# A change to a kernel

A Trainium2 kernel in raw Bass. Each change is traced through the code before it is run; then its result is given, and at the end why.

## The kernel

This version passes the check below. Parts that the changes do not touch are left out, as marked.

~~~python
import math
from contextlib import ExitStack
import concourse.bass as bass
from concourse import mybir
F32 = mybir.dt.float32
F32R = mybir.dt.float32r
BF16 = mybir.dt.bfloat16
I32 = mybir.dt.int32
U32 = mybir.dt.uint32
ALU = mybir.AluOpType
ACT = mybir.ActivationFunctionType
AX = mybir.AxisListType
P = 128
D = 256
# ... lines 15 to 24 left out
E, TOPK, NGRP = 32, 2, 2
NE = E * NGRP
HID = 128
WCOL = KC * 2 * HID + D
HALF = E // 2
EPS = 1e-5
BIG = float(2.0 ** 100)
SLOTS = NGRP * TOPK
class When:
    def __init__(self, u, p, n, first, last, base=0):
        self.u, self.p, self.n, self.first, self.last, self.base = u, p, n, first, last, base
        assert base % n == 0
    def live(self, lag):
        return not isinstance(self.u, int) or self.first <= self.item(lag) < self.last
# ... lines 39 to 42 left out
    def among(self, lag, n):
        return isinstance(self.u, int) and self.item(lag) < self.first + n
# ... lines 45 to 52 left out
def at(number, n, first, last):
    return When(number // n, number % n, n, first, last)
# ... lines 55 to 58 left out
class Steps:
    def __init__(self, eng, sem, size, item):
        self.eng, self.sem, self.base, self.size, self.n = eng, sem, item * size, size, 0
# ... lines 62 to 65 left out
    def need(self, n=None):
        self.eng.wait_ge(self.sem, self.base + (self.n if n is None else n))
# ... lines 68 to 78 left out
def due(n, after, count):
    b, odd = divmod(n - after, 2)
    return b if not odd and 0 <= b < count else None
# ... lines 82 to 85 left out
def bank_before(n, name, nb):
    for use in range(use_of(n, name) - JBANKS, use_of(n, name) - 6 * len(EVEN + ODD), -JBANKS):
# ... lines 88 to 92 left out
        elif due(then, AFTER[prior], nb) is not None:
            return prior, due(then, AFTER[prior], nb) + 1
    return None
def decoder_layer(nc, xT, x, cT, mask, wq, wk, wv, wo, xwq, xbq, xwk, xbk, xwv, xbv, xwo, xbo,
                  r0, g0, u0, d0, r1, g1, u1, d1, out):
    NB = x.shape[0]
    N = NB * P
    TILES = NB * TOPK + E
    NT = NGRP * TILES
    PACK = 4
    SPARE = 4
    ROW = D + 16
    CODE, OWNER = D, D + 1
    x2_d = nc.dram_tensor("x2_d", (N, D), F32).ap()
    xs_d = [nc.dram_tensor(f"xs{g}_d", (TILES * P, ROW), F32).ap() for g in range(NGRP)]
    y_d = nc.dram_tensor("y_d", (SPARE * P + N * SLOTS, D), F32).ap()
    y_of_token = y_d[SPARE * P:SPARE * P + N * SLOTS, :].rearrange("(t s) d -> t (s d)", s=SLOTS)
    acc_d = nc.dram_tensor("acc_d", (N, D), F32).ap()
    keep = ExitStack()
    with keep:
        def tile(stack, name, shape, dt=F32):
            return stack.enter_context(nc.sbuf_tensor(name, shape, dt))
        def sem(name):
            return keep.enter_context(nc.semaphore(name))
        banks = [keep.enter_context(nc.psum_tensor(f"bank{i}", [P, 512], F32)) for i in range(8)]
        ident = tile(keep, "ident", [P, P])
        ones_b = tile(keep, "ones_b", [P, P], BF16)
        picked = tile(keep, "picked", [P, NE], BF16)
        weight = tile(keep, "weight", [P, NB, SLOTS])
        CHUNK = 8
        PLACES = 7 * CHUNK
        PIECES = 2 * KC + 1
        CHUNK_LOAD = 16 * PIECES
        moe_at = -(-nc.sbuf_base // 32) * 32
# ... lines 127 to 133 stand in the diff
            place = (group * E + first) % PLACES
            dst = moe[:, place:place + n, :]
            if piece < 2 * KC:
                k, j = divmod(piece, 2)
                eng.dma_start(dst[:, :, piece * HID:(piece + 1) * HID],
                              (gate, up)[j][first:first + n, k * P:(k + 1) * P, :].rearrange("e p h -> p e h")).then_inc(moe_in, 16)
            else:
                eng.dma_start(dst[:, :, KC * 2 * HID:WCOL],
                              down[first:first + n, :, :].rearrange("e p d -> p e d")).then_inc(moe_in, 16)
        def first_half(eng, half):
            if half:
                eng.wait_ge(moe_in, 2 * CHUNK_LOAD)
            for piece in range(PIECES):
                for c in (0, 1):
                    load_piece(eng, 0, half * HALF + c * CHUNK, CHUNK, piece)
        def tiles_with(b):
            return min(2 * (b + 1) + E, TILES)
        with ExitStack() as one:
# ... lines 152 to 159 left out
            assert nc.sbuf_base == moe_at + E * WCOL * 4
# ... lines 161 to 169 left out
            iota_e = sb("iota_e", [P, E])
            code = sb("code", [P, SLOTS])
# ... lines 172 to 198 left out
            top8, top8i = sb("top8", [P, NGRP, 8]), sb("top8i", [P, NGRP, 8], U32)
            below = sb("below", [P, NE + NGRP])
            soft = below
            soft_sum, soft_inv = sb("soft_sum", [P, NGRP]), sb("soft_inv", [P, NGRP])
            choice = [sb(f"choice{p}", [P, NGRP, TOPK]) for p in (0, 1)]
            hot = [sb(f"hot{p}", [P, NGRP, TOPK, E]) for p in (0, 1)]
            hot_b = sb("hot_b", [P, NGRP, E], BF16)
            rank_b = sb("rank_b", [P, SLOTS])
            place = [sb(f"place{p}", [P, SLOTS], I32) for p in (0, 1)]
            xrow = [sb(f"xrow{p}", [P, SLOTS, ROW]) for p in (0, 1)]
            blocks, first, beyond, rank_first, new_first = (
                sb(n, [P, NGRP, E]) for n in ("blocks", "first", "beyond", "rank_first", "new_first"))
            step_first, rows_of = new_first, beyond
            opened, free_block, same_group = (sb(n, [P, NGRP, 1 + E]) for n in ("opened", "free_block", "same_group"))
            opens = opened[:, :, 1:1 + E]
            SCORES, PV, JB = banks[0:4], banks[4], banks[5:8]
            HALVES = (slice(0, P // 2), slice(P // 2, P))
            ROWS = P // 4
            ALL = 4 * NB
# ... lines 218 to 229 left out
            placed = [sem(f"placed{p}") for p in (0, 1)]
# ... lines 231 to 237 left out
            yT_in, xyT_in = sem("yT_in"), sem("xyT_in")
            made = {n: sem(f"made_{n}") for n in AFTER}
            moved = {n: sem(f"moved_{n}") for n in AFTER}
            x1_ready, x1b_ready, x2_ready = sem("x1_ready"), sem("x1b_ready"), sem("x2_ready")
            xmask_ready = sem("xmask_ready")
            soft_ready = sem("soft_ready")
            hot_ready, place_ready, xrow_ready, owner_in = sem("hot_ready"), sem("place_ready"), sem("xrow_ready"), sem("owner_in")
            filled, open_step, first_ready, rows_of_ready = (
                sem(n) for n in ("filled", "open_step", "first_ready", "rows_of_ready"))
            inv_ready, xinv_ready = sem("inv_ready"), sem("xinv_ready")
            place_step, norm1_step, norm2_step, route_step, weigh_step = (
                sem(n) for n in ("place_step", "norm1_step", "norm2_step", "route_step", "weigh_step"))
            var_ready, rsqrt_ready = ([sem(f"{n}{w}") for w in (1, 2)] for n in ("var_ready", "rsqrt_ready"))
            W_IN = 12 * 16
# ... lines 252 to 258 stand in the diff
                n = i - FIRST_CLEAR + 1
                return min(8 * min(n, LEAD) + 2 * max(n - LEAD, 0), TILES)
            def clears_for(b):
                n = 0
                while clear_to(FIRST_CLEAR + n - 1) < tiles_with(b):
                    n += 1
                return n
            staged = [sem(f"staged{p}") for p in (0, 1)]
            split_first, split_high, split_low = sem("split_first"), sem("split_high"), sem("split_low")
            HIGH_DONE = [(split_first, 1), (split_high, 1), (split_high, 2), (split_high, 3)]
            LOW_DONE = [(split_first, 2), (split_first, 3), (split_low, 1), (split_low, 2)]
            split_weights = (wq_s, wk_s, wv_s, wo_s)
            xk_others, xk_ready = sem("xk_others"), sem("xk_ready")
            x_high, x_split, y_high, y_split = sem("x_high"), sem("x_split"), sem("y_high"), sem("y_split")
            def steps_of(double_step):
                for n in range(FROM, TO + 1):
                    double_step(n)
            def heads_of(m):
                return divmod(m, 2) if 0 <= m < 2 * NB else None
            def live(m):
                return 0 <= m < 2 * NB
            def job_of(n, name):
                return due(n, AFTER[name], NB)
# ... lines 282 to 310 left out
            def split_pair(n):
                pair, rest = divmod(n + 5, 4)
                return pair if not rest and 1 <= pair < NB // 2 else None
            with nc.Block() as block:
                @block.sync
                def _(sp):
# ... lines 317 to 332 left out
                    for k in range(KC):
                        for g, r in enumerate((r0, r1)):
                            sp.dma_start(router_s[:, k, g * E:(g + 1) * E], r[k * P:(k + 1) * P, :]).then_inc(weights_in, 16)
                    stage(2, wv)
                    stage(3, wo)
                    def double_step(n):
                        pair = split_pair(n + 3)
                        if pair is not None:
                            sp.wait_ge(x_split, pair)
                            load_pair(pair)
                        b = due(n, 1, NB)
                        if b is not None:
# ... lines 345 to 347 left out
                        b = due(n, 2, NB)
                        if b is not None:
                            wait(sp, moved["o1"], b)
                            sp.dma_start(x_s[:, :], x[bass.ds(b, 1), :, :].rearrange("o p n -> (o p) n")).then_inc(x_in, 16)
                        b = due(n, 3, NB)
                        if b is not None:
                            wait(sp, xmask_ready, b)
                            sp.dma_start(mask_s[:, :], mask[bass.ds(b, 1), :, :].rearrange("o p n -> (o p) n")).then_inc(mask_in, 16)
                        b = due(n, 9, NB)
                        if b is not None:
# ... lines 358 to 361 left out
                        if n == 2 * NB - 1:
                            sp.wait_ge(made["v1"], NB)
                            first_half(sp, 0)
                        if n == 2 * NB + 2:
                            sp.wait_ge(mixed, 2 * NB)
                            first_half(sp, 1)
                    def clear_blocks(i):
                        first, last = clear_to(i - 1), clear_to(i)
                        if first == last:
                            return
                        if i == FIRST_CLEAR:
                            sp.wait_ge(consts, 1)
                        wait(sp, cleared, CLEAR * (i - FIRST_CLEAR))
                        for xs in xs_d:
                            sp.dma_start(xs[first * P:last * P, :].rearrange("(n p) d -> p n d", p=P),
                                         blank[:, :, :].broadcast_to([P, last - first, ROW])).then_inc(cleared, 16)
                    steps_of(double_step)
# ... lines 379 to 389 stand in the diff
                        p = pair % 2
                        pool.wait_ge(x_high, pair + 1)
                        nc.gpsimd.tensor_tensor(xT_p[p][1][:, :, :, :], xT_s[:, :, :, :], xT_p[p][0][:, :, :, :].bitcast(F32), ALU.subtract).then_inc(x_split, 1)
                    nc.gpsimd.memset(blank[:, :, :], 0.0).then_inc(consts, 1)
                    nc.gpsimd.memset(ident[:, :], 0.0).then_inc(consts, 1)
                    nc.gpsimd.memset(ones_b[:, :], 1.0 / P).then_inc(consts, 1)
                    nc.gpsimd.memset(causal[:, :], 0.0).then_inc(consts, 1)
                    nc.gpsimd.memset(before_b[:, :], -1.0 / P).then_inc(consts, 1)
                    nc.gpsimd.memset(own8[:, :], 1.0).then_inc(consts, 1)
                    nc.gpsimd.iota(code[:, :], pattern=[[1, SLOTS]], base=SPARE * P, channel_multiplier=SLOTS,
                                   allow_small_or_imprecise_dtypes=True).then_inc(consts, 1)
                    nc.gpsimd.iota(iota_e[:, :], pattern=[[1, E]], base=0, channel_multiplier=0,
                                   allow_small_or_imprecise_dtypes=True).then_inc(consts, 1)
                    nc.gpsimd.memset(blocks[:, :, :], 0.0).then_inc(consts, 1)
                    nc.gpsimd.memset(first[:, :, :], 0.0).then_inc(consts, 1)
                    nc.gpsimd.memset(same_group[:, :, 0:1], 0.0).then_inc(consts, 1)
                    nc.gpsimd.memset(same_group[:, :, 1:1 + E], 1.0).then_inc(consts, 1)
# ... lines 407 to 417 left out
                    nc.gpsimd.affine_select(out=causal[:, :], in_=causal[:, :], compare_op=ALU.is_ge, fill=-BIG,
                                            base=0, pattern=[[-1, P]], channel_multiplier=1).then_inc(consts, 1)
                    nc.gpsimd.affine_select(out=before_b[:, :], in_=before_b[:, :], compare_op=ALU.is_ge, fill=0.0,
                                            base=0, pattern=[[-1, P]], channel_multiplier=1).then_inc(consts, 1)
                    nc.gpsimd.affine_select(out=own8[:, :], in_=own8[:, :], compare_op=ALU.is_ge, fill=0.0,
                                            base=0, pattern=[[-XD, XPC]], channel_multiplier=1).then_inc(consts, 1)
                    pool.wait_ge(consts, 24)
                    nc.gpsimd.affine_select(out=own8[:, :], in_=own8[:, :], compare_op=ALU.is_ge, fill=0.0,
                                            base=XD - 1, pattern=[[XD, XPC]], channel_multiplier=-1).then_inc(consts, 1)
                    pool.wait_ge(consts, 25)
                    nc.gpsimd.tensor_tensor(own_half[:, :], own8[:, 0:XHALF], own8[:, XHALF:XPC], ALU.add).then_inc(consts, 1)
                    pool.wait_ge(consts, 26)
                    nc.gpsimd.tensor_tensor(own_head[:, :], own_half[:, 0:2], own_half[:, 2:4], ALU.add).then_inc(consts, 1)
# ... lines 431 to 435 left out
                    def split_y(m):
                        b, g = heads_of(m)
                        c = slice(g * PH, (g + 1) * PH)
# ... lines 439 to 444 left out
                    def spread_keys(b):
                        keys = xkD[:, b % 2, :, :, :]
                        pool.wait_ge(moved["xk"], b + 1)
                        nc.gpsimd.tensor_tensor(keys[:, :, 1, :], keys[:, :, 0, :], spread(own_head[:, 1:2], 2, P).broadcast_to([P, KC, P]),
                                                ALU.mult).then_inc(xk_others, 1)
                        pool.wait_ge(xk_others, b + 1)
                        nc.gpsimd.tensor_tensor(keys[:, :, 0, :], keys[:, :, 0, :], spread(own_head[:, 0:1], 2, P).broadcast_to([P, KC, P]),
                                                ALU.mult).then_inc(xk_ready, 1)
# ... lines 453 to 455 left out
                    def open_blocks(b):
# ... lines 457 to 459 left out
                        steps.done(g.tensor_tensor(new_first[:, :, :], free_block[:, :, 0:E], blocks[:, :, :], ALU.subtract))
                        g.tensor_tensor(blocks[:, :, :], blocks[:, :, :], opens, ALU.add)
                        steps.need(1)
                        steps.done(g.tensor_tensor(step_first[:, :, :], new_first[:, :, :], first[:, :, :], ALU.subtract))
                        g.tensor_copy(opened[:, :, 0:1], free_block[:, :, E:1 + E])
                        steps.need(2)
                        steps.done(g.tensor_tensor(rows_of[:, :, :], beyond[:, :, :], step_first[:, :, :], ALU.mult))
                        steps.done(g.tensor_tensor(new_first[:, :, :], opens, step_first[:, :, :], ALU.mult))
                        steps.need(3)
                        g.tensor_tensor(rows_of[:, :, :], rank_first[:, :, :], rows_of[:, :, :], ALU.add).then_inc(rows_of_ready, 1)
                        steps.need(4)
                        g.tensor_tensor(first[:, :, :], first[:, :, :], new_first[:, :, :], ALU.add).then_inc(first_ready, 1)
                    def token_rows(b):
                        p = b % 2
                        wait(pool, placed[p], b // 2 * PLACED)
                        pool.wait_ge(x2_ready, b + 1)
                        nc.gpsimd.tensor_copy(xrow[p][:, :, 0:D], spread(x2[p][:, :], 1, SLOTS))
                        nc.gpsimd.tensor_scalar(xrow[p][:, :, CODE], code[:, :], float(b * P * SLOTS), None, ALU.add).then_inc(xrow_ready, 1)
                    def scatter(b, slots):
                        p = b % 2
                        if 0 in slots:
                            pool.wait_ge(xrow_ready, b + 1)
                            pool.wait_ge(place_ready, b + 1)
                            pool.wait_ge(owner_in, b + 1)
                            pool.wait_ge(cleared, CLEAR * clears_for(b))
                        for j in slots:
                            nc.gpsimd.indirect_dma_start(
                                xs_d[j // TOPK][:, :], bass.IndirectOffsetOnAxis(ap=place[p][:, j:j + 1].bitcast(U32), axis=0),
                                xrow[p][:, j, :], None).then_inc(placed[p], 16)
                    def double_step(n):
                        if live(n - 2):
                            split_y(n - 2)
                        b = due(n, 4, NB)
                        if b is not None:
                            spread_keys(b)
# ... lines 495 to 501 stand in the diff
                        if b is not None:
                            root(1, b)
                        b = due(n, 4, NB)
                        if b is not None:
# ... lines 506 to 512 stand in the diff
                        if b is not None:
                            root(0, b)
# ... lines 515 to 520 stand in the diff
                @block.tensor
                def _(pe):
                    def chunks(out_ap, lhs, rhs, n=KC):
                        for k in range(n):
                            last = nc.tensor.matmul(out_ap, lhs(k), rhs(k), start=(k == 0), stop=(k == n - 1))
                        return last
                    def split_chunks(out_ap, lhs, rhs, n):
                        todo = [(k, *hs) for k in range(n) for hs in PASSES]
                        for i, (k, a, b) in enumerate(todo):
                            last = nc.tensor.matmul(out_ap, lhs(a, k), rhs(b, k), start=(i == 0), stop=(i == len(todo) - 1))
                        return last
                    def free_bank(n, name):
                        prior = bank_before(n, name, NB)
                        if prior:
                            wait(pe, xyT_in if prior[0] == "xy" else moved[prior[0]], prior[1])
                    def job(n, name):
                        b = job_of(n, name)
                        if b is None:
# ... lines 539 to 612 left out
                    def cross_score(x):
# ... lines 614 to 618 left out
                        for r in range(4):
                            rows = slice(r * ROWS, (r + 1) * ROWS)
# ... lines 621 to 623 left out
                    def turn(n):
# ... lines 625 to 630 left out
                        for h in range(GH):
                            for side in (0, 1):
                                half = slice(side * P // 2, (side + 1) * P // 2)
# ... lines 634 to 636 left out
                    def cross_turn(n):
# ... lines 638 to 644 left out
                        for h in range(GH):
                            for side in (0, 1):
                                half = slice(side * P // 2, (side + 1) * P // 2)
# ... lines 648 to 711 left out
                def _(act):
# ... lines 713 to 748 left out
                    def move_qk(n, name):
                        b = job_of(n, name)
                        if b is None:
# ... lines 752 to 757 left out
                    def move_v(n, name):
                        b = job_of(n, name)
                        if b is not None:
# ... lines 761 to 763 left out
                    def owners(n):
                        b = due(n, 11, NB)
                        if b is None:
                            return
                        act.wait_ge(route_step, b * 6 + 6)
                        wait(act, placed[b % 2], b // 2 * PLACED)
                        nc.scalar.copy(xrow[b % 2][:, :, OWNER], choice[b % 2][:, :, :].rearrange("p g k -> p (g k)")).then_inc(owner_in, 1)
                    def soften(n):
                        b = due(n, AFTER["route"], NB)
                        if b is not None:
                            act.wait_ge(moved["route"], b + 1)
                            nc.scalar.activation(soft[:, :], below[:, :], ACT.Exp).then_inc(soft_ready, 1)
                    def move_xk(n):
                        b = job_of(n, "xk")
                        if b is None:
# ... lines 779 to 786 left out
                    def double_step(n):
# ... lines 788 to 801 left out
                        else:
# ... lines 803 to 809 left out
                            owners(n)
                        if n in (FROM, FROM + 1):
                            weight_high(nc.scalar.copy, act, n - FROM + 2)
                    steps_of(double_step)
                @block.vector
                def _(dve):
# ... lines 816 to 824 left out
                    def four_masked(dst, heads, bias, least, side):
                        for i in range(PH):
                            h = side * PH + i
                            last = nc.vector.tensor_tensor_reduce(dst[:, h, :], heads(h), bias[:, :], -1.0, float("inf"),
                                                                  ALU.add, ALU.min, least[:, h:h + 1])
# ... lines 830 to 851 left out
                    def normalise(n, side):
                        if not live(n):
                            return
                        h, count = slice(side * PH, (side + 1) * PH), 2 * n + side + 1
# ... lines 856 to 858 left out
                        nc.vector.tensor_tensor(prob[:, n % 2, h, :], prob[:, n % 2, h, :], spread(inv[:, h], 2, P), ALU.mult).then_inc(normed, 1)
                    def cross_normalise(n, side):
# ... lines 861 to 863 left out
                        h, count = slice(side * PH, (side + 1) * PH), 2 * x + side + 1
# ... lines 865 to 867 left out
                        nc.vector.tensor_tensor(xprob[:, x % 2, h, :], xprob[:, x % 2, h, :], spread(xinv[:, h], 2, P), ALU.mult).then_inc(xnormed, 1)
                    def move_transposed(n, name):
                        b = job_of(n, name)
                        if b is not None:
# ... lines 872 to 874 left out
                    def residual(n, name, w, step, total_s, other, ready, count):
# ... lines 876 to 879 left out
                        nc.vector.tensor_tensor(total_s[:, :], jb(n, name)[:, 0:D], other[:, :], ALU.add).then_inc(moved[name], 1)
# ... lines 881 to 883 left out
                    def variance(steps, w):
# ... lines 885 to 887 left out
                        nc.vector.tensor_scalar(spread_v[:, w:w + 1], mv[:, w, 1:2], EPS, None, ALU.add).then_inc(var_ready[w], 1)
                    def rank_moves(n):
                        b = due(n, 11, NB)
                        if b is None:
                            return
                        dve.wait_ge(made["rank"], b + 1)
                        rank, count = (jb(n, "rank")[:, c:c + NE].rearrange("p (g e) -> p g e", g=NGRP) for c in (0, NE))
                        wait(dve, first_ready, b)
                        nc.vector.tensor_tensor(beyond[:, :, :], rank, blocks[:, :, :], ALU.is_ge)
                        nc.vector.tensor_tensor(rank_first[:, :, :], rank, first[:, :, :], ALU.add)
                        nc.vector.tensor_tensor(opens, count, blocks[:, :, :], ALU.is_gt).then_inc(moved["rank"], 1)
                        dve.wait_ge(moved["rank"], b + 1)
                        nc.vector.tensor_tensor_scan(*(a[:, :, :].rearrange("p g e -> p (g e)") for a in (free_block, same_group, opened)), 0.0,
                                                     ALU.mult, ALU.add).then_inc(filled, 1)
                    def place_tokens(n):
                        b = due(n, 12, NB)
                        if b is None:
                            return
                        p = b % 2
                        steps = Steps(dve, place_step, 2, b)
                        dve.wait_ge(rows_of_ready, b + 1)
                        steps.done(nc.vector.tensor_tensor(hot[p][:, :, :, :], hot[p][:, :, :, :],
                                                           spread(rows_of[:, :, :], 2, TOPK), ALU.mult))
                        steps.need(1)
                        steps.done(nc.vector.tensor_reduce(rank_b[:, :], hot[p][:, :, :, :].rearrange("p g k e -> p (g k) e"), AX.X, ALU.add))
                        steps.need(2)
                        nc.vector.tensor_scalar(place[p][:, :], rank_b[:, :], float(P), None, ALU.mult).then_inc(place_ready, 1)
                    def top_two(n):
                        b = job_of(n, "route")
                        if b is None:
# ... lines 918 to 920 left out
                        lg = jb(n, "route")[:, 0:NE].rearrange("p (g e) -> p g e", g=NGRP)
                        for g in range(NGRP):
                            steps.done(nc.vector.max(top8[:, g, :], lg[:, g, :]))
                        steps.need()
                        for g in range(NGRP):
                            steps.done(nc.vector.max_index(top8i[:, g, :], top8[:, g, :], lg[:, g, :]))
                        steps.done(nc.vector.tensor_tensor(below[:, NE:NE + NGRP], top8[:, :, 1], top8[:, :, 0], ALU.subtract))
                        nc.vector.tensor_tensor(below[:, 0:NE].rearrange("p (g e) -> p g e", g=NGRP), lg,
                                                top8[:, :, 0:1].broadcast_to([P, NGRP, E]), ALU.subtract).then_inc(moved["route"], 1)
                        steps.need(4)
                        steps.done(nc.vector.tensor_copy(choice[b % 2][:, :, :], top8i[:, :, 0:TOPK]))
                    def weigh(n):
                        b = due(n, 10, NB)
                        if b is None:
                            return
                        steps = Steps(dve, weigh_step, 4, b)
                        w_batch = weight[:, bass.ds(b, 1), :].rearrange("p o (g k) -> p (o g) k", g=NGRP)
                        dve.wait_ge(route_step, b * 6 + 6)
                        steps.done(nc.vector.tensor_tensor(hot[b % 2][:, :, :, :].rearrange("p g k e -> p (g k) e"), spread(iota_e[:, :], 1, SLOTS),
                                                           spread(choice[b % 2][:, :, :].rearrange("p g k -> p (g k)"), 2, E), ALU.is_equal))
                        dve.wait_ge(soft_ready, b + 1)
                        steps.done(nc.vector.tensor_reduce(soft_sum[:, :], soft[:, 0:NE].rearrange("p (g e) -> p g e", g=NGRP), AX.X, ALU.add))
                        steps.need(1)
                        steps.done(nc.vector.tensor_tensor(hot_b[:, :, :], hot[b % 2][:, :, 0, :], hot[b % 2][:, :, 1, :], ALU.add))
# ... lines 945 to 947 left out
                        nc.vector.tensor_tensor(picked[:, :], picked[:, :], hot_b[:, :, :].rearrange("p g e -> p (g e)"), ALU.add).then_inc(hot_ready, 1)
                        steps.need(4)
                        nc.vector.tensor_scalar(w_batch[:, :, 0], soft_inv[:, :], 1.0 / NGRP, None, ALU.mult)
                        nc.vector.scalar_tensor_tensor(w_batch[:, :, 1], soft[:, NE:NE + NGRP], 1.0 / NGRP, soft_inv[:, :], ALU.mult, ALU.mult)
                    def even_step(n):
# ... lines 953 to 956 left out
                        if b2 is not None:
                            steps2 = residual(n, "o2", 1, norm2_step, sum2, x1b[b2 % 2], x1b_ready, b2 + 1)
                        normalise(n, 0)
                        if b2 is not None:
# ... lines 961 to 964 left out
                        if b is not None:
                            dve.wait_ge(made["xq"], b + 1)
                            for m in range(KC):
                                last = nc.vector.tensor_scalar(xqT[b % 2][:, m, :], jb(n, "xq")[:, m * P:(m + 1) * P], xbq_s[:, m:m + 1],
                                                               XD ** -0.5, ALU.add, ALU.mult)
                            last.then_inc(moved["xq"], 1)
                        if b2 is not None:
                            dve.wait_ge(rsqrt_ready[1], b2 + 1)
                            wait(dve, x2_out[b2 % 2], b2 // 2 * 16)
                            wait(dve, xrow_ready, b2 - 1)
                            nc.vector.tensor_scalar(x2[b2 % 2][:, :], sum2[:, :], mv[:, 1, 0:1], rs[:, 1:2],
                                                    ALU.subtract, ALU.mult).then_inc(x2_ready, 1)
                        if b is not None:
                            dve.wait_ge(mask_in, (b + 1) * 16)
                            nc.vector.tensor_scalar(xmask[b % 2][:, :], mask_s[:, :], 0.0, -BIG, ALU.is_equal, ALU.mult).then_inc(xmask_ready, 1)
                            dve.wait_ge(made["xv"], b + 1)
                            nc.vector.tensor_tensor(
                                xvD[b % 2][:, :, :].rearrange("p h (j d) -> p h j d", j=2)[:, :, :, 0:XD],
                                jb(n, "xv")[:, 0:D].rearrange("p (h j d) -> p h j d", h=4 * KC, j=2),
                                xbv_s[:, :].rearrange("p (h j d) -> p h j d", h=4 * KC, j=2), ALU.add).then_inc(moved["xv"], 1)
# ... lines 985 to 990 stand in the diff
                        cross_normalise(n - 1, 1)
                        normalise(n, 0)
                        normalise(n, 1)
                        b1 = job_of(n, "o1")
                        if b1 is not None:
                            steps1 = residual(n, "o1", 0, norm1_step, sum1, x_s, x_in, (b1 + 1) * 16)
                            variance(steps1, 0)
                        top_two(n)
                        if b1 is not None:
                            dve.wait_ge(rsqrt_ready[0], b1 + 1)
# ... lines 1001 to 1007 stand in the diff
                            x_split_high(split_pair(n))
                        cross_normalise(n, 0)
                    def double_step(n):
                        odd_step(n) if n % 2 else even_step(n)
                    steps_of(double_step)
        with ExitStack() as two:
            def sb(name, shape, dt=F32):
                return tile(two, name, shape, dt)
            sb("moe_room", [P, PLACES, WCOL])
            assert nc.sbuf_base == moe_at + PLACES * WCOL * 4
            PLACE_BITS = PLACES.bit_length()
            assert PACK == 4 and PACK * PLACE_BITS <= 24
            NQ, NX, NTO, NR, NS = 4, 10, 8, 4, 8
            assert NTO == 2 * NQ
            FIRST, COMBINE, FINAL, STORE = E + 10, 4, 9, 16
            LAST_CHUNK = TILES + 11
            STEPS = NT + E
            assert nc.sbuf_base == moe_at + PLACES * WCOL * 4
# ... lines 1026 to 1028 left out
            wraps = flat[:, 2 * NT:2 * NT + TILES]
            places = flat[:, 2 * NT + TILES:3 * NT + TILES]
            packs = [flat[:, i * (NT // PACK):(i + 1) * (NT // PACK)] for i in (0, 1)]
            tabs = sb("tabs", [1, NT // PACK], I32)
            spare_no = sb("spare_no", [P, SPARE])
            xg_s = [sb(f"xg{q}", [P, D + 2]) for q in range(NX)]
            to = sb("to", [P, NTO], I32)
# ... lines 1036 to 1044 left out
            tabs_ready, pack_step, spare_ready, to_made = (
                sem(n) for n in ("tabs_ready", "pack_step", "spare_ready", "to_made"))
            xg_in = [sem(f"xg_in{q}") for q in range(NX)]
# ... lines 1048 to 1056 left out
                for piece in range(PIECES):
                    LATER.setdefault(tile_no + 3 * piece, []).append((c * CHUNK, CHUNK, piece, 4 + c))
            for h in (0, 1):
                for piece in range(PIECES):
                    LATER.setdefault(LAST_CHUNK + 4 * h, []).append((3 * CHUNK + h * CHUNK // 2, CHUNK // 2, piece, 7 + h))
            def tiles(iteration):
                for n in range(STEPS):
                    iteration(at(n, NQ, 0, NT), n)
            def combined(n, group=None):
                for g in range(NGRP):
                    b, odd = divmod(n - g * TILES - FIRST, 2)
                    if not odd and 0 <= b < NB and group in (None, g):
                        return g, b, g * NB + b
                return None
# ... lines 1071 to 1077 stand in the diff
                                    sp.wait_ge(y_made, TILES)
                                sp.wait_ge(moe_in, after * CHUNK_LOAD)
                            load_piece(sp, 1, first, count, piece)
                        if t.live(0):
                            q, g = n % NX, n // TILES
                            wait(sp, to_made, n - NX + 1)
                            sp.dma_start(xg_s[q][:, :], xs_d[g][(n - g * TILES) * P:(n - g * TILES + 1) * P, 0:D + 2]).then_inc(xg_in[q], 16)
                        done = combined(n - STORE)
                        if done:
                            g, b, k = done
                            p = k % NS
                            if g:
                                sp.wait_ge(out_ready, b + 1)
                                sp.dma_start(out[b, :, :], sums[p][:, :]).then_inc(stored[p], 16)
# ... lines 1092 to 1095 left out
                    for q in range(NQ):
                        sp.wait_ge(y_out[q], 16 * (NT // NQ))
                    for p in range(NS):
                        sp.wait_ge(stored[p], 16 * (NGRP * NB // NS))
                @block.gpsimd
                def _(pool):
# ... lines 1102 to 1105 left out
                    def iteration(t, n):
                        last = combined(n - COMBINE - 3, 1)
                        if last:
                            g, b, k = last
                            pool.wait_ge(var2_ready, b + 1)
                            r = slice(b % NR, b % NR + 1)
# ... lines 1112 to 1120 left out
                def _(pe):
                    pe.wait_ge(tabs_ready, 1)
                    word, next_word, at_place = (pe.alloc_register(n) for n in ("word", "next_word", "at_place"))
                    columns = [pe.alloc_register(f"column{q}") for q in range(NQ)]
                    loads = [pe.alloc_register(f"load{q}") for q in range(NQ)]
                    pe.reg_load(next_word, tabs[0:1, 0:1])
                    def find_weights(t, group):
                        q = t.slot(0)
                        if t.p == 0:
                            pe.reg_mov(word, next_word)
                        pe.reg_alu(at_place, word, q * PLACE_BITS, ALU.logical_shift_right)
                        pe.reg_alu(at_place, at_place, 2 ** PLACE_BITS - 1, ALU.bitwise_and)
                        pe.reg_alu(columns[q], at_place, WCOL, ALU.mult)
                        pe.reg_alu(at_place, at_place, CHUNK.bit_length() - 1, ALU.logical_shift_right)
                        if group:
                            pe.reg_alu(at_place, at_place, 4, ALU.add)
                        pe.reg_alu(at_place, at_place, (6, 7)[group], ALU.bitwise_and)
# ... lines 1138 to 1143 stand in the diff
                        return pe.snap(columns[q], min_val=0, max_val=(PLACES - 1) * WCOL)
                    def iteration(t, n):
                        if t.live(1):
                            gate_up, load = column(t.slot(1)), pe.snap(loads[t.slot(1)], min_val=0, max_val=9 * CHUNK_LOAD)
                        if t.live(0):
                            q = t.slot(0)
                            pe.wait_ge(xg_in[n % NX], (n // NX + 1) * 16)
                            wait(pe, xgt_in, t.item(1))
                            for k in range(KC):
                                last = nc.tensor.transpose(XB[q % 2][:, k * P:(k + 1) * P], xg_s[n % NX][:, k * P:(k + 1) * P], ident[:, :])
                            last.then_inc(xgt_made, 1)
                        if t.live(1):
                            q = t.slot(1)
                            pe.wait_ge(moe_in, load)
# ... lines 1158 to 1165 left out
                        if t.live(0):
                            find_weights(t, int(n >= TILES))
# ... lines 1168 to 1180 left out
                def _(act):
                    def iteration(t, n):
# ... lines 1183 to 1192 left out
                            q = t.slot(1)
                            act.wait_ge(gu_made, t.item(1) + 1)
                            nc.scalar.activation(gate_s[q % 2][:, :], GB[q % 2][:, 0:HID], ACT.Silu).then_inc(gate_in, 1)
                        now = combined(n)
                        if now:
                            g, b, k = now
                            wait(act, stored[k % NS], k // NS * 16)
                            act.dma_start(sums[k % NS][:, :], (x2_d, acc_d)[g][b * P:(b + 1) * P, :]).then_inc(sums_in[k % NS], 16)
                            wait(act, sum_ready, k - NR + 1)
                            for q in range(NQ):
                                act.wait_ge(y_out[q], 16 * -(-(g * TILES + tiles_with(b) - q) // NQ))
                            act.dma_start(rows[:, k % NR, :, :].rearrange("p j d -> p (j d)"),
                                          y_of_token[b * P:(b + 1) * P, g * TOPK * D:(g + 1) * TOPK * D]).then_inc(rows_in[k % NR], 16)
                    tiles(iteration)
# ... lines 1207 to 1224 stand in the diff
                    def iteration(t, n):
                        if t.live(1):
                            q, m = t.slot(1), t.item(1)
                            dve.wait_ge(gate_in, m + 1)
                            wait(dve, ht_made, t.item(2))
# ... lines 1230 to 1235 stand in the diff
                            dve.wait_ge(rows_in[k % NR], (k // NR + 1) * 16)
                            dve.wait_ge(sums_in[k % NS], (k // NS + 1) * 16)
                            s = sums[k % NS]
                            v.scalar_tensor_tensor(s[:, :], rows[:, k % NR, 0, :], weight_of(g, b, 0), s[:, :], ALU.mult, ALU.add).then_inc(part_ready, 1)
                        if t.live(3):
                            q = t.slot(3)
                            dve.wait_ge(y_made, t.item(3) + 1)
                            wait(dve, y_out[q], t.turn(3) * 16)
                            v.tensor_copy(y_s[q][:, :], YB[q % 2][:, 0:D]).then_inc(y_in, 1)
                        if now:
                            dve.wait_ge(part_ready, k + 1)
                            v.scalar_tensor_tensor(s[:, :], rows[:, k % NR, 1, :], weight_of(g, b, 1), s[:, :], ALU.mult, ALU.add).then_inc(sum_ready, 1)
                        full = combined(n - COMBINE - 1, 1)
                        if full:
# ... lines 1250 to 1253 left out
                        if known:
# ... lines 1255 to 1259 left out
                            v.tensor_scalar(ve[:, r:r + 1], mv2[:, r, 1:2], EPS, None, ALU.add).then_inc(var2_ready, 1)
                        last = combined(n - FINAL, 1)
                        if last:
# ... lines 1263 to 1265 left out
                            v.tensor_scalar(s[:, :], s[:, :], mv2[:, r, 0:1], rstd[:, r:r + 1], ALU.subtract, ALU.mult).then_inc(out_ready, 1)
# ... lines 1267 to 1302 left out
~~~

## The check

Each version is built for the chip and then run in the instruction-level simulator with its race detector on. The run must end, and the outputs must be finite and agree with the reference within bounds. A version can fail by a data race, a semaphore race, a deadlock, NaN or inf, wrong values, a read of memory that it has not written, or a refusal by the build. The simulator fills memory that was never written with NaN and refuses most reads of bytes that still belong to an earlier tile.

## Change 1, to the kernel above

~~~diff
--- before.py
+++ after.py
@@ -127,7 +127,9 @@
         moe = nc.alloc_sbuf_tensor_at("moe", [P, PLACES, WCOL], F32, offset=moe_at)
         moe_cols = moe[:, :, :].rearrange("p e n -> p (e n)")
         owners = nc.alloc_sbuf_tensor_at("owners", [1, NT, 2], F32, offset=moe_at + PLACES * WCOL * 4)
-        owners_in = sem("owners_in")
+        owners_in, others_in = sem("owners_in"), sem("others_in")
+        KNOWN = 8
+        EARLY = 2 * (NB - KNOWN)
         moe_in = sem("moe_in")
         def load_piece(eng, group, first, n, piece):
             gate, up, down = ((g0, u0, d0), (g1, u1, d1))[group]
@@ -252,7 +254,8 @@
             PLACED = 16 * SLOTS
             CLEAR = 16 * NGRP
             FIRST_CLEAR, LEAD = -1, 5
-            FROM, TO = -4, 2 * NB + 13
+            FROM, TO = -4, 2 * NB + 11
+            DRAIN = NB - 5
             def clear_to(i):
                 if i < FIRST_CLEAR:
                     return 0
@@ -379,11 +382,12 @@
                     sp.wait_ge(cleared, CLEAR * clears_for(NB - 1))
                     for p in (0, 1):
                         sp.wait_ge(x2_out[p], 16 * (NB // 2))
+                    for b in (NB - KNOWN - 2, NB - KNOWN - 1):
+                        sp.wait_ge(placed[b % 2], PLACED * (b // 2 + 1))
+                    sp.dma_start(owners[:, 0:EARLY, :],
+                                 xs_d[0][0:EARLY * P, :].rearrange("(n p) d -> p n d", p=P)[0:1, :, CODE:OWNER + 1]).then_inc(owners_in, 16)
                     for p in (0, 1):
                         sp.wait_ge(placed[p], PLACED * (NB // 2))
-                    for g in range(NGRP):
-                        sp.dma_start(owners[:, g * TILES:(g + 1) * TILES, :],
-                                     xs_d[g].rearrange("(n p) d -> p n d", p=P)[0:1, :, CODE:OWNER + 1]).then_inc(owners_in, 16)
                 @block.gpsimd
                 def _(pool):
                     def x_low(pair):
@@ -495,7 +499,7 @@
                         b = due(n, 12, NB)
                         if b is not None:
                             open_blocks(b)
-                        b = due(n, 14, NB)
+                        b = due(n, 14, DRAIN)
                         if b is not None:
                             scatter(b, (0, 1))
                         b = due(n, 8, NB)
@@ -506,7 +510,7 @@
                             wait(pool, moved["o2"], b - 1)
                             pool.wait_ge(x1_ready, b + 1)
                             nc.gpsimd.tensor_tensor(x1b[b % 2][:, :], x1[b % 2][:, :], xbo_s[:, :], ALU.add).then_inc(x1b_ready, 1)
-                        b = due(n, 15, NB)
+                        b = due(n, 15, DRAIN)
                         if b is not None:
                             scatter(b, (2, 3))
                         b = due(n, 3, NB)
@@ -515,6 +519,9 @@
                         b = due(n, 11, NB)
                         if b is not None:
                             token_rows(b)
+                        b = due(n, 13, NB)
+                        if b is not None and b >= DRAIN:
+                            scatter(b, range(SLOTS))
                         if split_pair(n) is not None:
                             x_low(split_pair(n))
                     steps_of(double_step)
@@ -985,6 +992,9 @@
                         weigh(n)
                         cross_normalise(n, 0)
                     def odd_step(n):
+                        late = n >= 2 * DRAIN + 13
+                        if late:
+                            place_tokens(n - 1)
                         masked(n)
                         cross_masked(n)
                         move_transposed(n, "x2t")
@@ -1001,7 +1011,8 @@
                             wait(dve, x1b_ready, b1 - 1)
                             nc.vector.tensor_scalar(x1[b1 % 2][:, :], sum1[:, :], mv[:, 0, 0:1], rs[:, 0:1],
                                                     ALU.subtract, ALU.mult).then_inc(x1_ready, 1)
-                        place_tokens(n - 1)
+                        if not late:
+                            place_tokens(n - 1)
                         rank_moves(n)
                         if split_pair(n) is not None:
                             wait(dve, made["v1"], 2 * split_pair(n) - 2)
@@ -1071,7 +1082,14 @@
             with nc.Block() as block:
                 @block.sync
                 def _(sp):
+                    def other_owners():
+                        sp.dma_start(owners[:, EARLY:TILES, :],
+                                     xs_d[0][EARLY * P:TILES * P, :].rearrange("(n p) d -> p n d", p=P)[0:1, :, CODE:OWNER + 1]).then_inc(others_in, 16)
+                        sp.dma_start(owners[:, TILES:NT, :],
+                                     xs_d[1].rearrange("(n p) d -> p n d", p=P)[0:1, :, CODE:OWNER + 1]).then_inc(others_in, 16)
                     def iteration(t, n):
+                        if n == NX - 1:
+                            other_owners()
                         for first, count, piece, after in LATER.get(n, ()):
                             if piece == 0:
                                 if n == LAST_CHUNK:
@@ -1138,6 +1156,8 @@
                         pe.reg_alu(at_place, at_place, (2, 5)[group], ALU.add)
                         pe.reg_alu(at_place, at_place, CHUNK_LOAD, ALU.mult)
                         pe.reg_alu(loads[q], at_place, 2 * CHUNK_LOAD, ALU.max)
+                        if t.p == 2 and t.u + 1 == EARLY // PACK:
+                            pe.wait_ge(tabs_ready, 2)
                         if t.p == 2 and t.u + 1 < NT // PACK:
                             pe.reg_load(next_word, tabs[0:1, bass.ds(t.u + 1, 1)])
                     def column(q):
@@ -1207,18 +1227,26 @@
                 @block.vector
                 def _(dve):
                     v = nc.vector
-                    dve.wait_ge(owners_in, 16 * NGRP)
-                    v.tensor_scalar(wraps, owners[:, TILES:NT, 1], float(PLACES - E), -float(PLACES), ALU.is_ge, ALU.mult).then_inc(pack_step, 1)
-                    v.tensor_copy(places[:, 0:TILES], owners[:, 0:TILES, 1])
+                    def pack(first, last, at_step):
+                        words = slice(first // PACK, last // PACK)
+                        quads = places[:, first:last].rearrange("o (w n) -> o w n", n=PACK)
+                        v.scalar_tensor_tensor(packs[0][:, words], quads[:, :, 3], float(2 ** PLACE_BITS), quads[:, :, 2], ALU.mult, ALU.add).then_inc(pack_step, 1)
+                        dve.wait_ge(pack_step, at_step + 1)
+                        v.scalar_tensor_tensor(packs[1][:, words], packs[0][:, words], float(2 ** PLACE_BITS), quads[:, :, 1], ALU.mult, ALU.add).then_inc(pack_step, 1)
+                        dve.wait_ge(pack_step, at_step + 2)
+                        v.scalar_tensor_tensor(tabs[:, words], packs[1][:, words], float(2 ** PLACE_BITS), quads[:, :, 0], ALU.mult, ALU.add).then_inc(tabs_ready, 1)
+                    def pack_others():
+                        dve.wait_ge(others_in, 16 * 2)
+                        v.tensor_scalar(wraps, owners[:, TILES:NT, 1], float(PLACES - E), -float(PLACES), ALU.is_ge, ALU.mult).then_inc(pack_step, 1)
+                        v.tensor_copy(places[:, EARLY:TILES], owners[:, EARLY:TILES, 1])
+                        dve.wait_ge(pack_step, 4)
+                        v.scalar_tensor_tensor(places[:, TILES:NT], owners[:, TILES:NT, 1], float(E), wraps, ALU.add, ALU.add).then_inc(pack_step, 1)
+                        dve.wait_ge(pack_step, 5)
+                        pack(EARLY, NT, 5)
+                    dve.wait_ge(owners_in, 16)
+                    v.tensor_copy(places[:, 0:EARLY], owners[:, 0:EARLY, 1]).then_inc(pack_step, 1)
                     dve.wait_ge(pack_step, 1)
-                    v.scalar_tensor_tensor(places[:, TILES:NT], owners[:, TILES:NT, 1], float(E), wraps, ALU.add, ALU.add).then_inc(pack_step, 1)
-                    dve.wait_ge(pack_step, 2)
-                    quads = places.rearrange("o (w n) -> o w n", n=PACK)
-                    v.scalar_tensor_tensor(packs[0], quads[:, :, 3], float(2 ** PLACE_BITS), quads[:, :, 2], ALU.mult, ALU.add).then_inc(pack_step, 1)
-                    dve.wait_ge(pack_step, 3)
-                    v.scalar_tensor_tensor(packs[1], packs[0], float(2 ** PLACE_BITS), quads[:, :, 1], ALU.mult, ALU.add).then_inc(pack_step, 1)
-                    dve.wait_ge(pack_step, 4)
-                    v.scalar_tensor_tensor(tabs[:, :], packs[1], float(2 ** PLACE_BITS), quads[:, :, 0], ALU.mult, ALU.add).then_inc(tabs_ready, 1)
+                    pack(0, EARLY, 1)
                     dve.wait_ge(spare_ready, 2)
                     def weight_of(g, b, j):
                         return weight[:, b, g * TOPK + j:g * TOPK + j + 1]
@@ -1230,6 +1258,8 @@
                             v.tensor_tensor(to[:, m % NTO:m % NTO + 1], xg_s[m % NX][:, CODE:CODE + 1], spare_no[:, m % SPARE:m % SPARE + 1],
                                             ALU.max).then_inc(to_made, 1)
                             v.tensor_tensor(h_s[q % 2][:, :], gate_s[q % 2][:, :], GB[q % 2][:, HID:2 * HID], ALU.mult).then_inc(h_in, 1)
+                        if n == NX + 4:
+                            pack_others()
                         now = combined(n - COMBINE)
                         if now:
                             g, b, k = now
~~~

### Trace

1. The diff, hunk by hunk.
 - Hunk 1 adds semaphore `others_in`, `KNOWN = 8` and `EARLY = 2 * (NB - KNOWN)`.
 - Hunk 2 changes `TO` from 2NB+13 to 2NB+11 and adds `DRAIN = NB - 5`.
 - Hunk 3 (SP, stage one) reads owner rows of tiles 0..EARLY-1 of `xs_d[0]` before the final `placed` waits. The group-wide loads leave this block.
 - Hunks 4 to 6 (Pool) keep offsets 14 and 15 for batches below DRAIN. Later batches scatter all four slots at offset 13.
 - Hunks 7 and 8 (DVE) move `place_tokens(n - 1)` to the front of late odd steps.
 - Hunk 9 (SP, stage two) adds `other_owners()` at n = NX-1 = 9, two DMAs into `owners` that increment `others_in`.
 - Hunk 10 (PE) adds `wait_ge(tabs_ready, 2)` before word EARLY/4.
 - Hunks 11 and 12 (DVE) pack `tabs` in two parts, the second at n = NX+4 = 14. They touch `owners`, `places`, `wraps`, `packs`, `tabs`, `pack_step` and `tabs_ready`.

2. Does the shorter TO drop work? `due(n, a, NB)` last fires at 2(NB-1)+a. Offset 13 gives 2NB+11, which is TO; offset 12 gives 2NB+10 and offset 11 gives 2NB+9. The old offsets 14 and 15 stop at DRAIN-1 = NB-6, at steps 2NB+2 and 2NB+3. Batch NB-5 scatters at 2NB+3, later in the same Pool step than slots (2, 3) of batch NB-6. No batch is lost or doubled.

3. Can the faster drain deadlock? At step 2b+13 Pool's `scatter(b, range(SLOTS))` waits for `place_ready` b+1. DVE makes it in odd step 2b+13, now first. That needs `rows_of_ready` b+1 from `open_blocks(b)` in Pool step 2b+12. `token_rows(b+1)`, in Pool step 2b+13, waits for batch b-1's scatter, issued at 2b+11 or, at the seam, earlier in the same step by offset 15. No cycle shows in printed lines.

4. Are `place`, `hot` and `beyond` reused safely? `place[p]` of batch b is rewritten after `rows_of_ready` b+1. Pool reaches that after `token_rows(b)` has waited for `placed[p]` of batch b-2. `rank_moves(n)` still follows `place_tokens(n - 1)` and overwrites `beyond` after its use. `weigh` of batch b+2 runs at 2b+14. These close.

5. Are the early owners known? After NB-8 batches each group has 256(NB-8) rows, which need at least 2(NB-8) = EARLY blocks of 128. A block opens because a row lands in it, and its row 0 is the first. SP waits for `placed` of batches NB-10 and NB-9, and each later scatter on that semaphore waits for the earlier one through `token_rows`. Later scatters write other rows than row 0 of these blocks. The DRAM read is sound by bytes.

6. Is the SBUF destination free when the early DMA lands? `owners` starts at `moe_at + PLACES * WCOL * 4`. With KC = 2, WCOL = 768, so this is 172032 bytes above `moe_at`; stage-one tensors resume at 32·768·4 = 98304. If stage one has more than 73728 bytes after that point, `owners` overlies a stage-one tensor. The old DMA followed every `placed` wait, so `xrow`, `place`, `hot` and `blocks` were finished. With `x2_out` and `cleared`, the new one waits for `placed` only through batch NB-9, while Pool and DVE may still run `token_rows`, `open_blocks` and `place_tokens`. The allocations that settle the overlap are left out, so this is open. Nothing printed orders the DMA after those users.

7. Do the two packing parts keep scratch apart? `wraps` starts at `flat[:, 2 * NT]`, and `owners` is [1, NT, 2], exactly 2·NT floats. This layout indicates that the first 2·NT floats of `flat` are the `owners` bytes, though the defining line is left out. `packs[0]` is floats 0..NT/4-1 and `packs[1]` is NT/4..NT/2-1, inside `owners`. The old code read all owners into `places` before writing either pack.

8. The new `pack(0, EARLY, 1)` writes packs while the later owners are still due. `packs[1][:, words]` covers floats NT/4 to NT/4+EARLY/4. With NT = 4NB+64:
 - NB = 32: floats 48..59, owners of tiles 24..29, below EARLY = 48. These were already consumed.
 - NB = 16: NT = 128, floats 32..35, owners of tiles 16 and 17, while EARLY = 16. These are the first bytes that `other_owners()` writes.
 The upper tile is 0.75·NB+6 against 2·NB-16, so they overlap for even NB up to 16.

9. Is that DMA ordered after the first pack? SP issues at n = 9. Its prior waits are `wait(sp, to_made, n - NX + 1)`, with counts below 0, and nothing on `tabs_ready` or `pack_step`. DVE may write `packs[1]` and read it for `tabs` while the DMA lands. For NB = 16 that is an unordered write against a write and a read. The value of NB is `x.shape[0]` and is not printed.

10. Is the second pack sound? `pack_step` reaches 3 in the first pack: one copy and two pack operations. `wraps` makes 4 and the group-1 places make 5. `pack(EARLY, NT, 5)` then waits for 6 and 7. The uncounted `tensor_copy` of `places[:, EARLY:TILES]` precedes two counted operations, and the waits for them pass before the pack reads it. Its output words in `tabs` are disjoint from those PE may be loading. Overwriting `owners` there is after both `others_in` completions and after the reads.

11. Can PE stop for ever at the new wait? It falls at tile EARLY-2, n = 2NB-18. With NB = 32 it is 46, far past DVE's n = 14. With NB = 16 it is 14, the same iteration. DVE there first needs `gate_in` 14, hence gate/up of item 13, which PE issues before `find_weights`. ACT's lines before Silu are left out, so a further dependence at that size cannot be excluded. SP's n = 9 needs nothing late.

12. Operand legality: the pack operations run on DVE over one SBUF partition with both tensor inputs there, and the strided `quads` views were used before. The new owner DMAs are plain SP copies of two adjacent fp32 values per tile. Instruction start order does not prove that a DMA has landed; the waits on `owners_in` 16 and `others_in` 32 are full counts, as the Trainium skill's DMA page requires. Two DMAs sharing `others_in` are waited for together.

13. Weighing. The drain schedule, owner availability and counts close. Two accesses lack an ordering edge: the early `owners` write against late stage-one tensors (step 6), and `other_owners()` against `packs[1]` (step 9). The first depends on a hidden allocation, the second on NB. Either would be reported as a data race; a hang at the PE wait ranks below both. At NB = 32, with stage one below the owners area, neither of these two accesses would race. The forecast leans to a race over the `owners` bytes, with real doubt.

Verdict before the run: it fails with a data race (chance of passing: 47 in 100).

### Result

The version passed the check.

## Why change 1 passed

A near version failed with a semaphore race:

~~~text
SemaphoreRace: SP (I-75987) increments semaphore 100:owners_in from 16 to 32 and is not ordered after DVE (I-112806)'s wait for it >= 16, which can be met by SP (I-1698) (incremented it to 16) and also by this update: on hardware the wait may pass after either.
~~~

From that version to this one:

~~~diff
--- before.py
+++ after.py
@@ -128,5 +128,5 @@
         moe_cols = moe[:, :, :].rearrange("p e n -> p (e n)")
         owners = nc.alloc_sbuf_tensor_at("owners", [1, NT, 2], F32, offset=moe_at + PLACES * WCOL * 4)
-        owners_in = sem("owners_in")
+        owners_in, others_in = sem("owners_in"), sem("others_in")
         KNOWN = 8
         EARLY = 2 * (NB - KNOWN)
@@ -1085,7 +1085,7 @@
                     def other_owners():
                         sp.dma_start(owners[:, EARLY:TILES, :],
-                                     xs_d[0][EARLY * P:TILES * P, :].rearrange("(n p) d -> p n d", p=P)[0:1, :, CODE:OWNER + 1]).then_inc(owners_in, 16)
+                                     xs_d[0][EARLY * P:TILES * P, :].rearrange("(n p) d -> p n d", p=P)[0:1, :, CODE:OWNER + 1]).then_inc(others_in, 16)
                         sp.dma_start(owners[:, TILES:NT, :],
-                                     xs_d[1].rearrange("(n p) d -> p n d", p=P)[0:1, :, CODE:OWNER + 1]).then_inc(owners_in, 16)
+                                     xs_d[1].rearrange("(n p) d -> p n d", p=P)[0:1, :, CODE:OWNER + 1]).then_inc(others_in, 16)
                     def iteration(t, n):
                         if n == NX - 1:
@@ -1237,5 +1237,5 @@
                         v.scalar_tensor_tensor(tabs[:, words], packs[1][:, words], float(2 ** PLACE_BITS), quads[:, :, 0], ALU.mult, ALU.add).then_inc(tabs_ready, 1)
                     def pack_others():
-                        dve.wait_ge(owners_in, 16 * 3)
+                        dve.wait_ge(others_in, 16 * 2)
                         v.tensor_scalar(wraps, owners[:, TILES:NT, 1], float(PLACES - E), -float(PLACES), ALU.is_ge, ALU.mult).then_inc(pack_step, 1)
                         v.tensor_copy(places[:, EARLY:TILES], owners[:, EARLY:TILES, 1])
~~~

The easiest place to break was the completion count of the split owner loads. The early load is issued in the first block, and no SP wait for it is printed before `other_owners()` at `n == NX - 1`. DVE's `dve.wait_ge(owners_in, 16)` could therefore still be pending when the later loads add their counts.

The near version put those loads on `owners_in`. Its message names SP's increment from 16 to 32 as unordered with that wait. Here they increment `others_in`, so only the early load can satisfy 16. `dve.wait_ge(others_in, 16 * 2)` is the sole wait on its semaphore and needs both loads in full.

The deciding rule comes from the message. The skill's DMA page gives the hardware ground: DMAs in flight that share a semaphore can fill a count before the earlier one has landed.

The new SP wait on `placed[b % 2]` also has later increments. `token_rows` waits `wait(pool, placed[p], b // 2 * PLACED)` before the next same-parity scatter, so they follow the full earlier count. Those `placed` counts also cover the scatters that fill row 0 of the EARLY blocks.

That the owner bytes do not collide with live stage-one tensors or with `packs` rests likely on the sizes; the pass is consistent with it.

The trace in hindsight. Step 13 went wrong in its forecast. Step 6 raised an overlap of `owners` with late stage-one tensors, and step 9 one of `other_owners()` with `packs[1]`. Both were stated as conditions, which step 13 ranked as the outcome. The overlap behind step 9 arises only for NB up to 16 and only if `flat` starts at the owner bytes; step 8's own case NB = 32 puts the pack in floats 48 to 59, tiles 24 to 29, below EARLY = 48. The pass shows neither race at the tested size, which is not printed. Step 10 has a false detail: the uncounted `tensor_copy` of `places[:, EARLY:TILES]` stands after the counted `wraps` operation, so only one counted operation, the group-1 `places` one, follows it before the pack's first read; `dve.wait_ge(pack_step, 5)` waits for that one.

Step 12 came nearest to the real point, noting full counts and that the two `others_in` loads are awaited together. It did not ask why a second semaphore exists. Setting `dve.wait_ge(owners_in, 16)` beside the unwaited SP issue at n = 9 would have shown it. Step 5 did name the `token_rows` wait that orders later increments of `placed`, but the same question was not put to `owners_in`.

To carry over. When one group of DMA loads is split into an early and a later part, check that no later load can raise, before the early part's count is full, the semaphore on which the early part's wait may still be pending; give the later part its own semaphore or order it after the first full count.
